# A change to a kernel

A Trainium2 kernel in raw Bass for eight cores. Each change is traced through the code before it is run; then its result is given, and at the end why.

## The inputs

From the reference program:

~~~python
kernel_name = 'mk_seq_postln_d1_jaxref_1024_d17573'
def setup_inputs(seed: int = 0):
    np.random.seed(seed)
    _w = jnp.asarray
    def _L0_attn_setup():
        import math
        import jax, jax.numpy as jnp
        import numpy as np
        DIM = 1024
        HID = 2048
        QKD = 128
        GSZ = 256
        NUM_BUCKETS = 32
        MAX_DIST = 128
        def _rel_pos_bias(rel_emb):
            pos = jnp.arange(GSZ)
            n = -(pos[None, :] - pos[:, None])
            nb = NUM_BUCKETS // 2
            ret = (n < 0).astype(jnp.int32) * nb
            n = jnp.abs(n)
            max_exact = nb // 2
            is_small = n < max_exact
            val_large = max_exact + (jnp.log(jnp.maximum(n, 1).astype(jnp.float32) / max_exact) / math.log(MAX_DIST / max_exact) * (nb - max_exact)).astype(jnp.int32)
            val_large = jnp.minimum(val_large, nb - 1)
            bucket = ret + jnp.where(is_small, n, val_large)
            return rel_emb[bucket, 0] * QKD ** 0.5
        key = jax.random.key(seed)
        ks = jax.random.split(key, 10)
        return {'x': jax.random.normal(ks[0], (4, 4096, DIM), dtype=jnp.float32), 'norm_g': jnp.ones((DIM,), jnp.float32), 'norm_b': jnp.zeros((DIM,), jnp.float32), 'W_h': 0.02 * jax.random.normal(ks[1], (DIM, HID * 2), jnp.float32), 'b_h': jnp.zeros((HID * 2,), jnp.float32), 'W_qk': 0.02 * jax.random.normal(ks[2], (DIM, QKD), jnp.float32), 'b_qk': jnp.zeros((QKD,), jnp.float32), 'qk_gamma': 1.0 + 0.02 * jax.random.normal(ks[3], (4, QKD), jnp.float32), 'qk_beta': jnp.zeros((4, QKD), jnp.float32), 'rel_emb': 0.02 * jax.random.normal(ks[4], (NUM_BUCKETS, 1), jnp.float32), 'W_o': 0.02 * jax.random.normal(ks[5], (HID, DIM), jnp.float32), 'b_o': jnp.zeros((DIM,), jnp.float32)}
    _L0_attn_in = _L0_attn_setup()
    def _L0_ffn_setup():
        import jax, jax.numpy as jnp
        import numpy as np
        HIDDEN = 1024
        INTER = 4096
        key = jax.random.key(seed)
        k1, k2, k3, k4, k5 = jax.random.split(key, 5)
        hidden_states = jax.random.normal(k1, (4, 2048, HIDDEN), dtype=jnp.float32)
        W1 = jax.random.normal(k2, (HIDDEN, INTER), dtype=jnp.float32) * (1.0 / np.sqrt(HIDDEN))
        b1 = jax.random.normal(k3, (INTER,), dtype=jnp.float32) * 0.02
        W2 = jax.random.normal(k4, (INTER, HIDDEN), dtype=jnp.float32) * (1.0 / np.sqrt(INTER))
        b2 = jax.random.normal(k5, (HIDDEN,), dtype=jnp.float32) * 0.02
        return {'hidden_states': hidden_states, 'W1': W1, 'b1': b1, 'W2': W2, 'b2': b2}
    _L0_ffn_in = _L0_ffn_setup()
    _d = {
        "L0_attn_x": _L0_attn_in["x"],
        "L0_attn_norm_g": _L0_attn_in["norm_g"],
        "L0_attn_norm_b": _L0_attn_in["norm_b"],
        "L0_attn_W_h": _L0_attn_in["W_h"],
        "L0_attn_b_h": _L0_attn_in["b_h"],
        "L0_attn_W_qk": _L0_attn_in["W_qk"],
        "L0_attn_b_qk": _L0_attn_in["b_qk"],
        "L0_attn_qk_gamma": _L0_attn_in["qk_gamma"],
        "L0_attn_qk_beta": _L0_attn_in["qk_beta"],
        "L0_attn_rel_emb": _L0_attn_in["rel_emb"],
        "L0_attn_W_o": _L0_attn_in["W_o"],
        "L0_attn_b_o": _L0_attn_in["b_o"],
        "L0_ffn_W1": _L0_ffn_in["W1"],
        "L0_ffn_b1": _L0_ffn_in["b1"],
        "L0_ffn_W2": _L0_ffn_in["W2"],
        "L0_ffn_b2": _L0_ffn_in["b2"],
    }
    _x0 = _d["L0_attn_x"]
    _d["L0_attn_x"] = jax.random.normal(jax.random.fold_in(jax.random.key(seed), 1), (8, 4096, 1024), dtype=_x0.dtype)
    del _x0
    return _d
~~~

## The kernel

This version passes the check below. Parts that the changes do not touch are left out, as marked.

~~~python
import numpy as np
import ml_dtypes
import concourse.bass as bass
import concourse.mybir as mybir
from concourse.bass_utils import run_bass_kernel_spmd
F32 = mybir.dt.float32
BF16 = mybir.dt.bfloat16
AF = mybir.ActivationFunctionType
ALU = mybir.AluOpType
DM = 1024
HID = 2048
QKD = 128
# ... lines 13 to 18 left out
NB = 8
# ... lines 20 to 29 left out
def unit_at(t, s):
    if t >= 8:
        return 4 * t + s
    return t // 4 * 8 + s * 4 + t % 4 if s < 2 else s * 8 + t
# ... lines 34 to 43 left out
def block_at(slot_of, u):
    for b in range(NB):
# ... lines 46 to 48 left out
def build_program():
    nc = bass.Bass("TRN2", target_bir_lowering=False, dynamic_dma_scratch_size=4096)
# ... lines 51 to 68 left out
    nf_sp = dtmp("nf_sp", [NB, 128, 4096], BF16)
    v_sp = dtmp("v_sp", [NT, 128, HID], BF16)
    hd_sp = dtmp("hd_sp", [NB, 128, 1536], BF16)
# ... lines 72 to 107 left out
    gated = at("gated", o, 16 * 512, BF16)
    gsum = at("gsum", o + 16384, 3 * 1024, BF16)
# ... lines 110 to 127 left out
    w1_at = wg_at + [o + 65536 + 7168 * k for k in range(3)] + [wo_at + 7168 * k for k in range(4)] + [o]
    w1 = [at(f"w1s{k}", w1_at[k], 3584, BF16) for k in range(16)]
    xs = [at("xs0", o + 32768, 7 * 2048, BF16), at("xs1", o + 87040, 7 * 2048, BF16)]
    h1st = at("h1st", o + 8192, 2 * 4096, BF16)
    snp = at("snp", o + 24576, 512, F32)
    snu3 = at("snu3", o + 26624, 512, F32)
    snu2 = at("snu2", o + 28672, 2 * 512, F32)
    b2 = at("b2s", o + 61440, 1024, F32)
    w2_at = [o + 32768 + 7168 * k for k in range(4)] + w1_at[:12]
    w2 = [at(f"w2s{k}", w2_at[k], 3584, BF16) for k in range(16)]
    g0_at = [o + 115712, o + 119808, o + 123904, wo_at + 28672, 68608, 72704, 76800]
    hg = [[at(f"hg0{q}", g0_at[q], 2048, BF16) for q in range(7)],
          [at(f"hg1{q}", o + 87040 + 4096 * q, 2048, BF16) for q in range(7)]]
    x3_at = [80896, 84992, o, o + 4096] + [o + 8192 + 4096 * k for k in range(4)]
    x3 = [at(f"x3{k}", x3_at[k], 1024, F32) for k in range(8)]
    pb = []
    for i in range(8):
        pb.append(nc.alloc_psum_tensor(f"pb{i}", [128, 512], F32))
    pT = pb[6][:, 0:256].bitcast(BF16)
    pT7 = pb[7][:, 0:256].bitcast(BF16)
    def sem(name):
        return nc.alloc_semaphore(name)
    def sems(name, n):
        return [nc.alloc_semaphore(f"{name}{i}") for i in range(n)]
    d_prm, d_id, d_wqk, d_row = (sem(n) for n in ("d_prm", "d_id", "d_wqk", "d_row"))
    d_x = sems("d_x", XR)
    d_wv = sems("d_wv", 2)
    d_bv = sems("d_bv", 2)
    d_wgo = sems("d_wgo", 4)
    d_nf = sems("d_nf", 4)
    d_nfb = sem("d_nfb")
    d_vst = sems("d_vst", 3)
    d_hst = sems("d_hst", 2)
    d_hr = sems("d_hr", 2)
    d_v = sem("d_v")
    d_xr = sems("d_xr", 4)
    d_x2o = sems("d_x2o", 4)
    d_x2bo = sems("d_x2bo", 2)
    d_wc = sems("d_wc", 8)
    d_w12 = sems("d_w12", 8)
    d_xs = sems("d_xs", 4)
    d_h1o = sems("d_h1o", 2)
    d_hg = sems("d_hg", 2)
    d_x2r = sems("d_x2r", 4)
    d_out = sems("d_out", 4)
# ... lines 173 to 179 stand in the diff
    def ring(t, n):
        return t % n, t // n
    def wt(eng, s, v):
        if v > 0:
            eng.wait_ge(S[s] if isinstance(s, str) else s, v)
    def bn_stats(ve, src, k):
        c = (k % 4) * 12
        wt(ve, "s_mv", k - 3)
        ve.bn_stats(bnst[:, c:c + 6], src[:, 0:512]).then_inc(S["s_bn"], 1)
        ve.bn_stats(bnst[:, c + 6:c + 12], src[:, 512:1024]).then_inc(S["s_bn"], 1)
        ve.wait_ge(S["s_bn"], 2 * k + 2)
        wt(ve, "s_nm", k - 7)
        m = (k % 8) * 2
        ve.bn_aggr(mv[:, m:m + 2], bnst[:, c:c + 12]).then_inc(S["s_mv"], 1)
    def rs_chain(gp, k):
        j, m = k % 8, (k % 8) * 2
        gp.wait_ge(S["s_mv"], k + 1)
        if k >= NT + 8:
            wt(gp, "s_x2f", min(k - NT - 7, NT))
            wt(gp, "s_no3", k - 2 * NT - 7)
        gp.tensor_scalar(veps[:, j:j + 1], mv[:, m + 1:m + 2], EPS, None, ALU.add).then_inc(S["s_ve"], 1)
        gp.wait_ge(S["s_ve"], k + 1)
        gp.tensor_tensor(rstd[:, j:j + 1], veps[:, j:j + 1], mhalf[:], ALU.pow).then_inc(S["s_rs"], 1)
        gp.wait_ge(S["s_rs"], k + 1)
        gp.tensor_scalar(nmr[:, j:j + 1], mv[:, m:m + 1], rstd[:, j:j + 1], -1.0, ALU.mult, ALU.mult).then_inc(S["s_nm"], 1)
    def tile3(g, j):
        return 8 * (g // 4) + 4 * j + g % 4
    def nfm_tok(t, c):
        b, i = divmod(t, 4)
        o_ = b % 4 * 4096 + c * 512 + i * 128
        return nfr[:, o_:o_ + 128]
    def nfr_free(eng, t):
        if t >= 16 and t % 4 == 0:
            b = t // 4 - 4
            eng.wait_ge(S["s_vmm"], unit_at(4 * b + 3, 3) + 1)
            eng.wait_ge(d_nf[b % 4], 16)
    def wo_q(k, q):
# ... lines 217 to 222 stand in the diff
    def emit_sync(sy):
        def load_bv(s):
            if s >= 2:
                sy.wait_ge(d_bv[s % 2], 16)
            sy.dma_start(out=bv[:, s * 512:(s + 1) * 512],
                         in_=bass.AP(bv_h.tensor, s * 512, [[0, 128], [1, 512]])).then_inc(d_bv[s % 2], 16)
        def load_x(t):
            i, n = ring(t, XR)
            wt(sy, "s_n0", t - 2 if t < 8 else t - XR + 1)
            sy.dma_start(out=xt[:, i * 1024:(i + 1) * 1024], in_=x_h[t * 128:(t + 1) * 128, :]).then_inc(d_x[i], 16)
        def store_nf(b):
            sy.wait_ge(S["s_nfa"], 4 * b + 4)
            sy.wait_ge(S["s_nfd"], 4 * b + 4)
            i = b % 4
            sy.dma_start(out=nf_sp[b, :, :], in_=nfr[:, i * 4096:(i + 1) * 4096]).then_inc(d_nf[i], 16)
        def store_v(q):
            i, n = ring(q, 3)
            sy.wait_ge(S["s_vsi"], 4 * q + 4)
            src = vst[:, i * 2048:(i + 1) * 2048]
            if q < 8:
                t0, s = unit(4 * q)
                dst = bass.AP(v_sp.tensor, t0 * 128 * HID + s * 512, [[HID, 128], [128 * HID, 4], [1, 512]])
            else:
                dst = v_sp[q, :, :]
            sy.dma_start(out=dst, in_=src).then_inc(d_vst[i], 16)
        def store_h(b):
            i, n = ring(b, 2)
            sy.wait_ge(S["s_hd"], b + 1)
            sy.dma_start(out=hd_sp[b, :, :], in_=hst[:, i * 1536:(i + 1) * 1536]).then_inc(d_hst[i], 16)
        def load_nfb(b):
            sy.wait_ge(d_nf[b % 4], 16 * (b // 4 + 1))
            sy.dma_start(out=nfb[:], in_=nf_sp[b, :, :]).then_inc(d_nfb, 16)
        def load_heads(b):
            i, n = ring(b, 2)
            wt(sy, d_hst[i], 16 * (b // 2 + 1))
            sy.dma_start(out=hring[i][:], in_=hd_sp[b, :, :]).then_inc(d_hr[i], 16)
        def load_v(t):
            i = t % 4
            sy.dma_start(out=vb[:, i * 2048:(i + 1) * 2048], in_=v_sp[t, :, :]).then_inc(d_v, 16)
        for t in range(3):
            load_x(t)
        for u in range(0, NU + 6):
            for t in range(3, NT):
                if t_slot(t - 5 if t >= 5 else 0) == u:
# ... lines 267 to 273 left out
            for b in range(NB):
# ... lines 275 to 278 left out
            if u == 119:
                sy.wait_ge(S["s_T"], NT)
                load_heads(0)
                sy.wait_ge(S["s_vmm"], unit_at(19, 3) + 1)
                wt(sy, d_nf[0], 32)
# ... lines 284 to 288 left out
        sy.wait_ge(S["s_vmm"], NU)
        sy.wait_ge(S["s_vad"], NU)
        sy.wait_ge(S["s_lkv"], NU)
        sy.wait_ge(S["s_hd"], NB)
        sy.wait_ge(S["s_lkT"], NB)
# ... lines 294 to 300 left out
        def store_x2(t):
            i = t % 4
            sy.wait_ge(S["s_x2bf"], t + 1)
            sy.dma_start(out=x2b_sp[t * 128:(t + 1) * 128, :],
                         in_=x2bf[:, t % 2 * 1024:(t % 2 + 1) * 1024]).then_inc(d_x2bo[t % 2], 16)
            sy.wait_ge(S["s_x2f"], t + 1)
            sy.dma_start(out=x2_sp[t * 128:(t + 1) * 128, :], in_=xr[:, i * 1024:(i + 1) * 1024]).then_inc(d_x2o[i], 16)
        def load_xs(p, q):
# ... lines 309 to 312 left out
            dst = bass.AP(xs[p % 2], q * 2048, [[7 * 2048, 128], [512, 4], [1, 512]])
# ... lines 314 to 320 left out
        sy.dma_start(out=bo[:], in_=bass.AP(bo_h.tensor, 0, [[0, 128], [1, 1024]])).then_inc(d_row, 16)
        sy.wait_ge(d_nf[3], 32)
# ... lines 323 to 325 left out
        for b in range(NB):
# ... lines 327 to 332 left out
            sy.wait_ge(S["s_gp3"], 8 * b + 8)
            if b + 1 < NB:
                sy.wait_ge(S["s_nfs"], 4 * b + 4)
                load_nfb(b + 1)
                sy.wait_ge(S["s_q"], 16 * b + 16)
                for t in range(4 * b + 4, 4 * b + 8):
                    load_v(t)
                if b + 2 < NB:
                    load_heads(b + 2)
            else:
# ... lines 343 to 345 left out
                sy.wait_ge(S["s_god"], 8 * NB)
                sy.wait_ge(S["s_gev"], 8 * NB)
# ... lines 348 to 351 left out
            if b + 1 < NB:
                load_xr(4 * b + 4)
            store_x2(4 * b + 1)
            if b + 1 < NB:
                load_xr(4 * b + 5)
        sy.wait_ge(S["s_wo"], 14 * NB)
# ... lines 358 to 362 left out
        sy.dma_start(out=b2[:], in_=bass.AP(b2_h.tensor, 0, [[0, 128], [1, 1024]])).then_inc(d_row, 16)
        def store_h1(r):
# ... lines 365 to 368 left out
            dst = bass.AP(h1_sp.tensor, 4 * p * 4 * 262144 + j * 256, [[2048, 128], [262144, 16], [1, 256]])
            sy.dma_start(out=dst, in_=bass.AP(h1st, i * 4096, [[8192, 128], [256, 16], [1, 256]])).then_inc(d_h1o[i], 16)
# ... lines 371 to 433 left out
    def emit_gpsimd(gp):
# ... lines 435 to 441 left out
        def norm0(t):
# ... lines 443 to 448 left out
            gp.tensor_scalar(n0[:, (t % 2) * 1024:(t % 2 + 1) * 1024], xt[:, i * 1024:(i + 1) * 1024],
                             rstd[:, j:j + 1], nmr[:, j:j + 1], ALU.mult, ALU.add).then_inc(S["s_n0"], 1)
        def heads(b):
            i, n = ring(b, 2)
            gp.wait_ge(S["s_qks"], b + 1)
            gp.wait_ge(S["s_init"], 1)
            wt(gp, "s_lkT", b)
            gp.tensor_scalar(lkfm[:], qkf[:], gs[:, 3:4], bs[:, 3:4], ALU.mult, ALU.add).then_inc(S["s_lk"], 1)
            if n:
                wt(gp, d_hst[i], 16 * n)
            for k, h in ((0, 0), (1, 2)):
                gp.tensor_scalar(hst[:, i * 1536 + k * 512:i * 1536 + (k + 1) * 512], qkf[:],
                                 gs[:, h:h + 1], bs[:, h:h + 1], ALU.mult, ALU.add)
            gp.tensor_scalar(hst[:, i * 1536 + 1024:i * 1536 + 1536], qkf[:],
                             gs[:, 1:2], bs[:, 1:2], ALU.mult, ALU.add).then_inc(S["s_hd"], 1)
        def sums_left(w, n, sem_, k):
            q = lambda i: w[:, 512 * i:512 * i + 512]
            if k == 0:
                gp.tensor_tensor(q(4), q(3), q(2), ALU.add).then_inc(sem_, 1)
            elif k == 1:
                gp.wait_ge(sem_, 4 * n + 1)
                gp.tensor_tensor(q(3), q(0), q(3), ALU.subtract).then_inc(sem_, 1)
            elif k == 2:
                gp.tensor_tensor(q(5), q(4), q(0), ALU.subtract).then_inc(sem_, 1)
            else:
                gp.wait_ge(sem_, 4 * n + 3)
                gp.tensor_tensor(q(6), q(1), q(5), ALU.subtract).then_inc(sem_, 1)
        for t in range(NT):
            norm0(t)
            if t == 0:
                gp.dma_start(out=wqk[:], in_=wqk_h[:, :]).then_inc(d_wqk, 16)
            if t in (1, 4, 6):
                load_wv((1, 4, 6).index(t) + 1)
            if t % 4 == 1 and t >= 5:
                heads(t // 4 - 1)
            if 8 <= t < 16:
                wt(gp, d_wgo[t % 4], 16 * ((t - 8) // 4))
                gp.dma_start(out=wgs[t - 8][:, 0:2048], in_=wg_h[t - 8, :, :]).then_inc(d_wgo[t % 4], 16)
            if 17 <= t < 25:
                k = t - 17
                gp.wait_ge(d_wgo[k % 4], 16 * (k // 4 + 2))
                gp.dma_start(out=wos[k][:], in_=wo_h[k, :, :]).then_inc(d_wgo[k % 4], 16)
            if 12 <= t < 28:
                n, h = divmod(t - 12, 2)
                gp.wait_ge(d_wgo[n % 4], 16 * (n // 4 + 1))
                for k in (2 * h, 2 * h + 1):
                    sums_left(wgs[n], n, S["s_wgs"], k)
        heads(7)
# ... lines 497 to 518 stand in the diff
            gp.wait_ge(d_hst[i], 64)
            gp.wait_ge(d_nf[2 + i], 32)
        for k in range(6):
            gp.wait_ge(d_wgo[k % 4], 16 * (k // 4 + 3))
            gp.tensor_tensor(wo_q(k, 4), wo_q(k, 3), wo_q(k, 0), ALU.subtract).then_inc(S["s_wotp"], 1)
            gp.wait_ge(S["s_wotp"], 4 * k + 1)
            gp.tensor_tensor(wo_q(k, 5), wo_q(k, 2), wo_q(k, 4), ALU.subtract).then_inc(S["s_wotp"], 1)
            gp.tensor_tensor(wo_q(k, 3), wo_q(k, 2), wo_q(k, 3), ALU.subtract).then_inc(S["s_wotp"], 1)
            gp.wait_ge(S["s_wotp"], 4 * k + 3)
            gp.tensor_tensor(wo_q(k, 6), wo_q(k, 1), wo_q(k, 5), ALU.subtract).then_inc(S["s_wotp"], 1)
        def sums_w1(k):
            gp.wait_ge(d_w12[k % 8], 16 * (k // 8 + 1))
            for i in range(4):
                sums_left(w1[k], k, S["s_w1s"], i)
        def sums_w2(k):
            q = lambda i: w2[k][:, 512 * i:512 * i + 512]
            gp.wait_ge(d_w12[k % 8], 16 * (k // 8 + 3))
            gp.tensor_tensor(q(4), q(3), q(0), ALU.subtract).then_inc(S["s_w2s"], 1)
            gp.wait_ge(S["s_w2s"], 4 * k + 1)
            gp.tensor_tensor(q(3), q(2), q(3), ALU.subtract).then_inc(S["s_w2s"], 1)
            gp.tensor_tensor(q(5), q(2), q(4), ALU.subtract).then_inc(S["s_w2s"], 1)
            gp.wait_ge(S["s_w2s"], 4 * k + 3)
            gp.tensor_tensor(q(6), q(1), q(5), ALU.subtract).then_inc(S["s_w2s"], 1)
        def x_plus(t):
            i, n = ring(t, 4)
            if t == 0:
                gp.wait_ge(d_row, 32)
                gp.tensor_scalar(bo[:], bo[:], 0.5, None, ALU.mult).then_inc(S["s_initp"], 1)
                gp.wait_ge(S["s_initp"], 2)
            gp.wait_ge(d_xr[i], 16 * (n + 1))
            gp.tensor_tensor(xr[:, i * 1024:(i + 1) * 1024], xr[:, i * 1024:(i + 1) * 1024], bo[:],
                             ALU.add).then_inc(S["s_xb"], 1)
        def x2(t):
            i, k = t % 4, (NT + t) % 8
            v = xr[:, i * 1024:(i + 1) * 1024]
            rs_chain(gp, NT + t)
            gp.wait_ge(S["s_nm"], NT + t + 1)
            wt(gp, d_x2bo[t % 2], 16 * (t // 2))
            if t == 0:
                gp.wait_ge(d_vst[1], 16 * 11)
                gp.wait_ge(d_vst[2], 16 * 10)
            gp.tensor_scalar(x2bf[:, t % 2 * 1024:(t % 2 + 1) * 1024], v, rstd[:, k:k + 1], nmr[:, k:k + 1],
                             ALU.mult, ALU.add).then_inc(S["s_x2bf"], 1)
            gp.wait_ge(S["s_x2bf"], t + 1)
            gp.tensor_scalar(v, v, rstd[:, k:k + 1], nmr[:, k:k + 1], ALU.mult, ALU.add).then_inc(S["s_x2f"], 1)
        def cast_w(k):
            src, dst = (w1_h, w1_sp) if k < 16 else (w2_h, w2_sp)
            wt(gp, d_wc[k % 8], 16 * (k // 8))
            gp.dma_start(out=dst[k % 16, :, :], in_=src[k % 16, :, :]).then_inc(d_wc[k % 8], 16)
        for b in range(NB):
            for t in range(4 * b, 4 * b + 4):
                if t < 28:
# ... lines 571 to 577 stand in the diff
            sums_w1(k)
            if k:
                x2(27 + k)
        for k in range(5, 16):
            sums_w1(k)
        for k in range(12, 16):
            gp.wait_ge(S["s_p3"], 4 * k - 30)
            cast_w(16 + k)
        for k in range(16):
            sums_w2(k)
        def add_b2(g):
            gp.wait_ge(d_x2r[g % 4], 32 * (g // 4 + 1))
            for j in range(2):
                i = (2 * g + j) % 8
                gp.tensor_tensor(x3[i][:], x3[i][:], b2[:], ALU.add).then_inc(S["s_b2"], 1)
        gp.wait_ge(d_row, 48)
        add_b2(0)
        for g in range(16):
            if g + 1 < 16:
                add_b2(g + 1)
            for j in range(2):
                rs_chain(gp, 2 * NT + 2 * g + j)
    def emit_tensor(te):
        def transposes(t):
            te.wait_ge(S["s_n0"], t + 1)
            if t == 0:
                te.wait_ge(d_id, 16)
            wt(te, "s_nfa", t)
            wt(te, "s_nfd", t)
            j = (t % 2) * 1024
            for c in range(8):
                dst = pT[:, c * 128:(c + 1) * 128] if c < 4 else pT7[:, (c - 4) * 128:(c - 3) * 128]
                mm = te.transpose(dst, n0[:, j + c * 128:j + (c + 1) * 128], ident[:])
            mm.then_inc(S["s_T"], 1)
        def qk(b):
            te.wait_ge(d_wqk, 16)
            n = 1 + max(t for t in range(NT) if t_slot(t) <= qk_slot(b))
            wt(te, "s_nfa", n)
            wt(te, "s_nfd", n)
            for c in range(8):
                o_ = b % 4 * 4096 + c * 512
                mm = te.matmul(pb[7][:], wqk[:, c * 128:(c + 1) * 128], nfr[:, o_:o_ + 512],
                               start=(c == 0), stop=(c == 7))
            mm.then_inc(S["s_qk"], 1)
        def lk_transpose(b):
# ... lines 623 to 626 left out
        def v_unit(u):
# ... lines 628 to 637 left out
            mm.then_inc(S["s_vmm"], 1)
# ... lines 639 to 646 left out
        def sim(k):
            b, g = divmod(k, 2)
            wt(te, d_hr[b % 2], 16 * (b // 2 + 1))
            if k == 0:
                te.wait_ge(S["s_qks"], NB)
                te.wait_ge(S["s_nfd"], NT)
            wt(te, "s_sma", k)
# ... lines 654 to 660 left out
            mm.then_inc(S["s_sim"], 1)
        for u in range(NU):
            for t in tiles_at(u):
                for b in range(NB):
# ... lines 665 to 689 left out
        def prodg(bank, n, qa, qb, first, last_):
            for c in range(4):
                w_ = qa * 512 + c * 128
                mm = te.matmul(bank[:, 0:256], wgs[n][:, w_:w_ + 128], g_rhs(c, qb),
                               start=(first and c == 0), stop=(last_ and c == 3), skip_group_check=True)
# ... lines 695 to 700 left out
        def g_p3(N):
            te.wait_ge(S["s_gc22"], N + 1)
            prodg(gate_c(N), N % 8, 6, 2, False, True).then_inc(S["s_gp3"], 1)
        def quad_mm(b, e, k):
            if k == 0:
                te.wait_ge(d_v, 64 * (b + 1))
                te.wait_ge(S["s_att"], 2 * b + 2)
# ... lines 708 to 710 left out
            if e % 2:
                wt(te, "s_god", 8 * b + e // 2)
            else:
                wt(te, "s_gev", 8 * b + e // 2)
# ... lines 715 to 723 left out
            mm.then_inc(S["s_q"], 1)
        def prodo(bank, b, j, qa, qb, first, last_):
            for k in range(8):
                if qa < 4:
                    odd, tile = ((1, 0), (0, 0), (0, 1), (1, 1))[qa]
                    o_ = (2 * k + odd) * 512 + (2 * j + tile) * 128
                    left = gated[:, o_:o_ + 128]
                else:
                    left = gsum[:, (qa - 4) * 1024 + k * 128:(qa - 4) * 1024 + (k + 1) * 128]
                if b == 0 and j == 0:
                    te.wait_ge(d_wgo[k % 4], 16 * (k // 4 + 3))
                    if qb >= 3 and k >= 6:
                        te.wait_ge(S["s_wotd"], 4 * (k - 6) + 4)
                    elif qb >= 3:
                        te.wait_ge(S["s_wotp"], 4 * k + 4)
                if j == 0 and qa < 2:
                    te.wait_ge(S["s_god" if qa == 0 else "s_gev"], 8 * b + k + 1)
                mm = te.matmul(bank[:], left, wo_q(k, qb), start=(first and k == 0), stop=(last_ and k == 7),
                               skip_group_check=True)
            mm.then_inc(S["s_wo"], 1)
        for b in range(NB):
            R = 14 * b
            for n in range(9):
                N = 8 * b + n
                A, B, C = pb[4 + n % 2], pb[2 if N else 6], gate_c(N)
                if n < 8:
                    if n == 0:
                        te.wait_ge(d_nfb, 16 * (b + 1))
# ... lines 752 to 756 left out
                    if b and n < 2:
                        te.wait_ge(S["s_r"], R - 7 if n == 0 else R)
                    prodg(A, n, 0, 0, True, False).then_inc(S["s_gp1"], 1)
                    if N == 0:
                        for u in range(NU - LAG, NU - 4):
                            linkv_unit(u)
                        te.wait_ge(S["s_lkt"], NB)
                        te.wait_ge(S["s_nfa"], NT)
                    wt(te, "s_gc11", N)
                    if n == 0 and b:
                        te.wait_ge(S["s_r"], R - 5)
                    if N == 1:
                        te.wait_ge(S["s_lbd"], 2)
                    prodg(B, n, 1, 1, True, True).then_inc(S["s_gp2"], 1)
                    if N == 0:
                        for u in range(NU - 4, NU):
                            linkv_unit(u)
                if n:
                    g_p4(N - 1)
                    quad_mm(b, 2 * n - 1, 2 * (n - 1))
                if n < 8:
                    te.wait_ge(S["s_gnp"], N + 1)
                    if n == 0:
                        te.wait_ge(S["s_nfs"], 4 * b + 2)
                    prodg(A, n, 5, 5, False, False).then_inc(S["s_gp6"], 1)
                if n:
                    g_p3(N - 1)
                if n < 8:
                    wt(te, "s_gc12", N - 1)
                    if n == 0 and b:
                        te.wait_ge(S["s_r"], R - 1)
                    if N == 0:
                        te.wait_ge(S["s_sma"], 2)
                    if N == 1:
                        te.wait_ge(S["s_gc11"], 1)
                    prodg(C, n, 4, 4, True, False).then_inc(S["s_gp5"], 1)
                if n:
                    quad_mm(b, 2 * n - 2, 2 * (n - 1) + 1)
                if n < 8:
                    te.wait_ge(S["s_gnu2"], N + 1)
                    if n == 0:
                        te.wait_ge(S["s_nfs"], 4 * b + 4)
                    prodg(A, n, 3, 3, False, False).then_inc(S["s_gp7"], 1)
                if n in (2, 4) and b + 1 < NB:
                    sim(2 * b + 1 + n // 2)
            for j in range(2):
                R = 14 * b + 7 * j
                A, B, C = pb[4 + j], pb[2], pb[3]
                wt(te, "s_gs21", 8 * b + 7 + j)
                prodo(A, b, j, 0, 0, True, False)
                if j == 0:
                    te.wait_ge(S["s_gc11"], 8 * b + 8)
# ... lines 809 to 815 stand in the diff
                    te.wait_ge(S["s_gc12"], 8 * b + 7)
                else:
# ... lines 818 to 827 stand in the diff
        def prod1(bank, n, qa, qb, first, last_):
            a, x = w1[n % 16], xs[n // 16 % 2]
            for c in range(4):
                mm = te.matmul(bank[:], a[:, qa * 512 + c * 128:qa * 512 + (c + 1) * 128],
                               x[:, qb * 2048 + c * 512:qb * 2048 + (c + 1) * 512],
                               start=(first and c == 0), stop=(last_ and c == 3), skip_group_check=True)
            return mm
        def p4(n):
            te.wait_ge(S["s_nu3"], n + 1)
            prod1(pb[4 + n % 2], n, 2, 6, False, True).then_inc(S["s_p4"], 1)
        def p3(n):
            te.wait_ge(S["s_c22"], n + 1)
            prod1(pb[6 + n % 2], n, 6, 2, False, True).then_inc(S["s_p3"], 1)
        for n in range(64):
            A, B, C = pb[4 + n % 2], pb[n % 2], pb[6 + n % 2]
            if n == 0:
                te.wait_ge(S["s_gc12"], 8 * NB)
                te.wait_ge(S["s_att"], 2 * NB)
                te.wait_ge(S["s_god"], 8 * NB)
                te.wait_ge(S["s_gev"], 8 * NB)
            p, k = divmod(n, 16)
            if n < 2:
                te.wait_ge(S["s_r"], 14 * NB - 7 + 7 * n)
            if n < 16:
                te.wait_ge(S["s_w1s"], 4 * n + 4)
            if k == 0:
                for q in range(4):
                    te.wait_ge(d_xs[q], 16 * (p + 1))
            wt(te, "s_c21", n - 1)
            prod1(A, n, 0, 0, True, False).then_inc(S["s_p1"], 1)
            wt(te, "s_c11", n - 1)
            prod1(B, n, 1, 1, True, True).then_inc(S["s_p2"], 1)
            if n:
                p4(n - 1)
            te.wait_ge(S["s_np"], n + 1)
            if k == 0:
                te.wait_ge(S["s_xsum"], 4 * p + 2)
            prod1(A, n, 5, 5, False, False).then_inc(S["s_p6"], 1)
            if n:
                p3(n - 1)
            wt(te, "s_c12", n - 1)
            prod1(C, n, 4, 4, True, False).then_inc(S["s_p5"], 1)
            te.wait_ge(S["s_nu2"], n + 1)
            if k == 0:
                te.wait_ge(S["s_xsum"], 4 * p + 4)
# ... lines 873 to 875 left out
        def prod2(bank, g, qa, qb, first, last_):
            h = hg[g % 2][qa]
            for k in range(16):
                if g == 0 and first:
# ... lines 880 to 882 left out
                mm = te.matmul(bank[:], h[:, k * 128:(k + 1) * 128], w2[k][:, qb * 512:(qb + 1) * 512],
                               start=(first and k == 0), stop=(last_ and k == 15), skip_group_check=True)
            return mm
        for g in range(16):
            A, B, C, D = pb[2 + g % 2], pb[g % 2], pb[6 + g % 2], pb[4 + g % 2]
            if g == 0:
                te.wait_ge(S["s_r"], 14 * NB)
# ... lines 890 to 906 left out
    def emit_scalar(sc):
# ... lines 908 to 931 left out
        def snap_gnp(N):
            sc.wait_ge(S["s_gp1"], N + 1)
            wt(sc, "s_gc11", N)
            if N == 0:
                for i in range(2, 4):
                    sc.wait_ge(d_nf[i], 32)
# ... lines 938 to 951 left out
        def silu21(N):
            sc.wait_ge(S["s_gp4"], N + 1)
            wt(sc, "s_god", N)
# ... lines 955 to 960 left out
        for b in range(NB):
# ... lines 962 to 979 left out
        def h1_q(n, q):
            return bass.AP(h1st, (n // 2 % 2) * 4096 + q * 256 + (n % 2) * 128, [[8192, 128], [1024, 4], [1, 128]])
# ... lines 982 to 1004 left out
    def emit_vector(ve):
# ... lines 1006 to 1014 left out
        def nfm_evict(t):
            ve.wait_ge(S["s_T"], t + 1)
            nfr_free(ve, t)
            for c in range(4, 8):
                a = ve.tensor_scalar(nfm_tok(t, c), pT7[:, (c - 4) * 128:(c - 3) * 128],
                                     prm[:, P_NG + c:P_NG + c + 1], prm[:, P_NB + c:P_NB + c + 1],
                                     ALU.mult, ALU.add)
            a.then_inc(S["s_nfd"], 1)
        def attn_add(k):
            ve.wait_ge(S["s_sim"], k + 1)
            wt(ve, "s_att", k)
            if k == 0:
                ve.wait_ge(S["s_init"], 2)
            ve.tensor_tensor(sims[:], pb[7][:], biasT[:], ALU.add).then_inc(S["s_sma"], 1)
        def attn_sq(k):
            b, g = divmod(k, 2)
            ve.wait_ge(S["s_sma"], k + 1)
            if b >= 2:
                wt(ve, "s_q", 16 * (b - 1))
            if k == 2:
                ve.wait_ge(d_nf[3], 32)
            ve.scalar_tensor_tensor(attnT[b % 2][:, g * 512:(g + 1) * 512], sims[:], 0.0, sims[:],
                                    ALU.max, ALU.mult).then_inc(S["s_att"], 1)
        for t in range(3):
            stats_a(t)
        for u in range(NU):
# ... lines 1041 to 1047 left out
            if (b := block_at(lkt_slot, u)) is not None:
                ve.wait_ge(S["s_lkT"], b + 1)
                if b >= 2:
                    wt(ve, "s_lkv", unit_at(4 * (b - 2) + 3, 3) + 1)
# ... lines 1052 to 1055 left out
            ve.wait_ge(S["s_vmm"], u + 1)
            wt(ve, "s_vsi", u - 2)
            ve.tensor_tensor(vtmp[:, (u % 3) * 512:(u % 3 + 1) * 512], pb[4 + u % 2][:],
                             bv[:, s * 512:(s + 1) * 512], ALU.add).then_inc(S["s_vad"], 1)
            if u in (122, 125):
                attn_add((u - 122) // 3)
            if u in (123, 126):
                attn_sq((u - 123) // 3)
        def c11g(N):
            ve.wait_ge(S["s_gp2"], N + 1)
            ve.wait_ge(S["s_gnp"], N + 1)
            wt(ve, "s_gev", N - 1)
            ve.tensor_tensor(g1[:, N % 2 * 512:N % 2 * 512 + 256], pb[2 if N else 6][:, 0:256], gnp[:],
                             ALU.add).then_inc(S["s_gc11"], 1)
        def c12g(N):
            ve.wait_ge(S["s_gp3"], N + 1)
            ve.wait_ge(S["s_gnu2"], N + 1)
            ve.tensor_tensor(g1[:, N % 2 * 512 + 256:(N % 2 + 1) * 512], pb[6 if N % 2 else 3 if N else 7][:, 0:256],
                             gnu2[:, N % 2 * 256:(N % 2 + 1) * 256], ALU.add).then_inc(S["s_gc12"], 1)
        def c22g(N):
            ve.wait_ge(S["s_gp5"], N + 1)
            ve.wait_ge(S["s_gnu3"], N + 1)
            ve.tensor_tensor(g2[:, 256:512], pb[6 if N % 2 else 3 if N else 7][:, 0:256], gnu3[:], ALU.add).then_inc(S["s_gc22"], 1)
        def product_odd(N):
            e = 2 * (N % 8) + 1
            ve.wait_ge(S["s_q"], 2 * N + 1)
            ve.wait_ge(S["s_gs21"], N + 1)
            ve.tensor_tensor(gated[:, e * 512:(e + 1) * 512], pb[1][:], g2[:], ALU.mult).then_inc(S["s_god"], 1)
        def product_even(N):
            e = 2 * (N % 8)
            ve.wait_ge(S["s_q"], 2 * N + 2)
            ve.wait_ge(S["s_gs1"], N + 1)
            ve.tensor_tensor(gated[:, e * 512:(e + 1) * 512], pb[0][:], g1[:, N % 2 * 512:(N % 2 + 1) * 512],
                             ALU.mult).then_inc(S["s_gev"], 1)
        def wo_sums(k, h):
            if h == 0:
                ve.wait_ge(d_wgo[k % 4], 16 * (k // 4 + 3))
                if k == 6:
                    ve.wait_ge(S["s_vsi"], NU)
                    for i in range(2):
                        ve.wait_ge(d_hst[i], 64)
                ve.tensor_tensor(wo_q(k, 4), wo_q(k, 3), wo_q(k, 0), ALU.subtract).then_inc(S["s_wotd"], 1)
                ve.wait_ge(S["s_wotd"], 4 * k - 23)
                ve.tensor_tensor(wo_q(k, 5), wo_q(k, 2), wo_q(k, 4), ALU.subtract).then_inc(S["s_wotd"], 1)
            else:
# ... lines 1101 to 1129 stand in the diff
            bank, t, h, after = ((4 + j, ta, 0, 0), (2, ta, 0, 1), (4 + j, ta, 1, 0), (3, tb, 1, 0), (4 + j, tb, 1, 4),
                                 (3, ta, 1, 3), (4 + j, tb, 0, 0))[k]
            ve.wait_ge(S["s_wo"], R + k + 1)
            if k == 0:
                ve.wait_ge(S["s_xb"], tb + 1)
            if after:
                ve.wait_ge(S["s_r"], R + after)
            if k in (0, 2, 3, 6):
                ve.scalar_tensor_tensor(x_half(t, h), x_half(t, h), 2.0, pb[bank][:], ALU.mult,
                                        ALU.add).then_inc(S["s_r"], 1)
            else:
                ve.tensor_tensor(x_half(t, h), pb[bank][:], x_half(t, h), ALU.add).then_inc(S["s_r"], 1)
        def stats2(t):
            ve.wait_ge(S["s_r"], 7 * (t // 2) + 6 + t % 2)
            bn_stats(ve, xr[:, t % 4 * 1024:(t % 4 + 1) * 1024], NT + t)
        def x_sum(p, k):
            q = lambda i: xs[p % 2][:, 2048 * i:2048 * i + 2048]
            for i in ((3, 0), (2,), (), (1,))[k]:
                ve.wait_ge(d_xs[i], 16 * (p + 1))
            if k in (1, 3):
                ve.wait_ge(S["s_xsum"], 4 * p + k)
            o_, a_, b_ = ((4, 3, 0), (5, 2, 4), (3, 2, 3), (6, 1, 5))[k]
            ve.tensor_tensor(q(o_), q(a_), q(b_), ALU.subtract).then_inc(S["s_xsum"], 1)
        for b in range(NB):
            for n in range(9):
                N = 8 * b + n
                if n:
                    c22g(N - 1)
                if n < 8:
                    c11g(N)
                if N == 0:
                    ve.wait_ge(S["s_lkv"], NU)
                    ve.wait_ge(S["s_vsi"], NU)
                    ve.wait_ge(d_vst[2], 16 * 10)
                    for s in range(2, 4):
                        ve.tensor_copy(linkv[:, s * 512:(s + 1) * 512], pb[s][:]).then_inc(S["s_lbd"], 1)
                if n:
                    product_odd(N - 1)
                    c12g(N - 1)
                if b + 1 < NB and n in (3, 5):
                    attn_add(2 * b + 2 + n // 5)
                if b + 1 < NB and n in (4, 6):
                    attn_sq(2 * b + 2 + n // 6)
                if b == 0 and n in (1, 2, 7, 8):
                    wo_sums(6 + n // 7, (n + 1) % 2 if n < 3 else n - 7)
# ... lines 1175 to 1194 stand in the diff
            add_wo(b, 1, 1)
            add_wo(b, 1, 2)
            if b == NB - 1:
                x_sum(0, 0)
            add_wo(b, 1, 3)
            add_wo(b, 1, 4)
            if b == NB - 1:
                x_sum(0, 1)
            else:
                stats2(t + 1)
            add_wo(b, 1, 5)
            if b == NB - 1:
                x_sum(0, 2)
            else:
                stats2(t + 2)
            add_wo(b, 1, 6)
            if b == NB - 1:
                x_sum(0, 3)
                stats2(t + 1)
            else:
                stats2(t + 3)
        def h1_q(n, q):
            return bass.AP(h1st, (n // 2 % 2) * 4096 + q * 256 + (n % 2) * 128, [[8192, 128], [1024, 4], [1, 128]])
        def c11(n):
            r = n // 2
            ve.wait_ge(S["s_p2"], n + 1)
            ve.wait_ge(S["s_np"], n + 1)
            if r >= 2:
                wt(ve, d_h1o[r % 2], 16 * (r // 2))
            ve.tensor_tensor(h1_q(n, 0), pb[n % 2][:], snp[:], ALU.add).then_inc(S["s_c11"], 1)
        def c12(n):
            ve.wait_ge(S["s_p3"], n + 1)
            ve.wait_ge(S["s_nu2"], n + 1)
            ve.tensor_tensor(h1_q(n, 2), pb[6 + n % 2][:], snu2[:, (n % 2) * 512:(n % 2 + 1) * 512],
                             ALU.add).then_inc(S["s_c12"], 1)
        def c22(n):
            ve.wait_ge(S["s_p5"], n + 1)
            ve.wait_ge(S["s_nu3"], n + 1)
            ve.tensor_tensor(h1_q(n, 3), pb[6 + n % 2][:], snu3[:], ALU.add).then_inc(S["s_c22"], 1)
        def relu1(r):
            o_ = (r % 2) * 4096
            ve.wait_ge(S["s_c12"], 2 * r + 2)
            for lo, w in ((0, 256), (512, 512)):
                v = bass.AP(h1st, o_ + lo, [[8192, 128], [1024, 4], [1, w]])
                i_ = ve.tensor_scalar(v, v, 0.0, None, ALU.max)
            i_.then_inc(S["s_rl"], 1)
        def h_sum(g, k):
# ... lines 1242 to 1244 left out
            elif k != 1:
                wt(ve, "s_hsum", 4 * g + (1 if k == 2 else 3))
            o_, a_, b_, op = ((4, 3, 2, ALU.add), (3, 0, 3, ALU.subtract), (5, 4, 0, ALU.subtract),
                              (6, 1, 5, ALU.subtract))[k]
# ... lines 1249 to 1267 left out
        def add3(g, k):
# ... lines 1269 to 1276 left out
            ve.tensor_tensor(x_, pb[bank + g % 2][:], x_, ALU.add).then_inc(S["s_ad"], 1)
# ... lines 1278 to 1280 left out
        def norm3(g, j):
# ... lines 1282 to 1284 left out
            ve.tensor_scalar(x3[t % 8][:], x3[t % 8][:], mv[:, 2 * k:2 * k + 1], rstd[:, k:k + 1],
                             ALU.subtract, ALU.mult).then_inc(S["s_no3"], 1)
# ... lines 1287 to 1385 left out
~~~

## The check

Each version is built for the chip and then run in the instruction-level simulator with its race detector on. The run must end, and the outputs must be finite and agree with the reference within bounds. A version can fail by a data race, a semaphore race, a deadlock, NaN or inf, wrong values, a read of memory that it has not written, or a refusal by the build. The simulator fills memory that was never written with NaN and refuses most reads of bytes that still belong to an earlier tile.

## Change 1, to the kernel above

~~~diff
--- before.py
+++ after.py
@@ -173,7 +173,7 @@
     names = ("s_init s_initp s_bn s_mv s_ve s_rs s_nm s_n0 s_T s_nfa s_nfd s_vmm s_vad s_vsi s_lkv s_qk s_qks "
              "s_lk s_hd s_lkT s_lkt s_wgs s_nfs s_lba s_lbd "
              "s_gp1 s_gp2 s_gp4 s_gp6 s_gp3 s_gp5 s_gp7 s_gnp s_gnu2 s_gnu3 s_gc11 s_gc12 s_gc22 s_gs1 s_gs21 "
-             "s_q s_god s_gev s_sim s_sma s_att s_gsum s_wotp s_wotd s_wo s_r s_xb s_x2f s_x2bf "
+             "s_q s_god s_gev s_sim s_sma s_att s_gsum s_gsp s_wotp s_wotd s_wo s_r s_xb s_x2f s_x2bf "
              "s_w1s s_xsum s_p1 s_p2 s_p6 s_p5 s_p7 s_p4 s_p3 s_np s_nu2 s_nu3 s_c21 s_c11 s_c12 s_c22 s_rl "
              "s_w2s s_b2 s_hsum s_q1 s_q2 s_q6 s_q5 s_q7 s_q3 s_q4 s_ad s_no3").split()
     S = {n: sem(n) for n in names}
@@ -217,6 +217,11 @@
         if q < 4:
             return wos[k][:, q * 512:(q + 1) * 512]
         return wot[3 * k + q - 4][:]
+    def g_quarter(j, q):
+        odd, tile = ((1, 0), (0, 0), (0, 1), (1, 1))[q]
+        return bass.AP(gated, odd * 512 + (2 * j + tile) * 128, [[8192, 128], [1024, 8], [1, 128]])
+    def g_sum(i):
+        return bass.AP(gsum, (i - 4) * 1024, [[3072, 128], [128, 8], [1, 128]])
     def x_half(t, h):
         o_ = t % 4 * 1024 + h * 512
         return xr[:, o_:o_ + 512]
@@ -497,22 +502,43 @@
         def quarter(q):
             c, h = q
             return bass.AP(nfb, c * 2048 + h * 256, [[4096, 128], [512, 4], [1, 256]])
-        def nf_sums(b):
+        def nf_sums(b, k):
             b11, b21, b12, b22 = (quarter(q) for q in ((0, 0), (1, 0), (0, 1), (1, 1)))
             r = lambda i: bass.AP(nfs, (i - 4) * 1024, [[3072, 128], [256, 4], [1, 256]])
-            gp.wait_ge(d_nfb, 16 * (b + 1))
-            if b == 0:
-                gp.wait_ge(S["s_vmm"], unit_at(23, 3) + 1)
-                gp.wait_ge(d_nf[1], 32)
+            if k == 0:
+                gp.wait_ge(d_nfb, 16 * (b + 1))
+                if b == 0:
+                    gp.wait_ge(S["s_vmm"], unit_at(23, 3) + 1)
+                    gp.wait_ge(d_nf[1], 32)
+                else:
+                    gp.wait_ge(S["s_gp3"], 8 * b)
+                gp.tensor_tensor(r(4), b12, b11, ALU.subtract).then_inc(S["s_nfs"], 1)
+            elif k == 1:
+                gp.wait_ge(S["s_nfs"], 4 * b + 1)
+                gp.tensor_tensor(r(5), b22, r(4), ALU.subtract).then_inc(S["s_nfs"], 1)
+            elif k == 2:
+                gp.tensor_tensor(b12, b22, b12, ALU.subtract).then_inc(S["s_nfs"], 1)
             else:
-                gp.wait_ge(S["s_gp3"], 8 * b)
-            gp.tensor_tensor(r(4), b12, b11, ALU.subtract).then_inc(S["s_nfs"], 1)
-            gp.wait_ge(S["s_nfs"], 4 * b + 1)
-            gp.tensor_tensor(r(5), b22, r(4), ALU.subtract).then_inc(S["s_nfs"], 1)
-            gp.tensor_tensor(b12, b22, b12, ALU.subtract).then_inc(S["s_nfs"], 1)
-            gp.wait_ge(S["s_nfs"], 4 * b + 3)
-            gp.tensor_tensor(r(6), b21, r(5), ALU.subtract).then_inc(S["s_nfs"], 1)
-        nf_sums(0)
+                gp.wait_ge(S["s_nfs"], 4 * b + 3)
+                gp.tensor_tensor(r(6), b21, r(5), ALU.subtract).then_inc(S["s_nfs"], 1)
+        def g_sums(b, k):
+            if k == 0:
+                gp.wait_ge(S["s_god"], 8 * b + 8)
+                gp.wait_ge(S["s_gev"], 8 * b + 8)
+                gp.wait_ge(S["s_wo"], 14 * b + 4)
+                gp.tensor_tensor(g_sum(4), g_quarter(1, 3), g_quarter(1, 2), ALU.add).then_inc(S["s_gsp"], 1)
+            elif k == 1:
+                gp.wait_ge(S["s_gsp"], 4 * b + 1)
+                gp.wait_ge(S["s_gsum"], 4 * b + 4)
+                gp.tensor_tensor(g_sum(5), g_sum(4), g_quarter(1, 0), ALU.subtract).then_inc(S["s_gsp"], 1)
+            elif k == 2:
+                gp.tensor_tensor(g_quarter(1, 3), g_quarter(1, 0), g_quarter(1, 3), ALU.subtract).then_inc(S["s_gsp"], 1)
+            else:
+                gp.wait_ge(S["s_gsp"], 4 * b + 2)
+                gp.wait_ge(S["s_wo"], 14 * b + 6)
+                gp.tensor_tensor(g_sum(6), g_quarter(1, 1), g_sum(5), ALU.subtract).then_inc(S["s_gsp"], 1)
+        for k in range(4):
+            nf_sums(0, k)
         gp.wait_ge(S["s_lkv"], NU)
         gp.wait_ge(S["s_vsi"], NU)
         for i in range(2):
@@ -571,7 +597,12 @@
                     cast_w(t)
                 x_plus(t)
             if b + 1 < NB:
-                nf_sums(b + 1)
+                nf_sums(b + 1, 0)
+            for k in range(4):
+                g_sums(b, k)
+            if b + 1 < NB:
+                for k in range(1, 4):
+                    nf_sums(b + 1, k)
                 for t in range(4 * b, 4 * b + 4):
                     x2(t)
         for k in range(5):
@@ -809,7 +840,7 @@
                 else:
                     te.wait_ge(S["s_r"], R - 5)
                 prodo(B, b, j, 1, 1, True, True)
-                te.wait_ge(S["s_gsum"], 8 * b + 4 * j + 2)
+                te.wait_ge(S["s_gsp" if j else "s_gsum"], 4 * b + 2)
                 te.wait_ge(S["s_r"], R + 1)
                 prodo(A, b, j, 5, 5, False, False)
                 if j == 0:
@@ -818,10 +849,10 @@
                     te.wait_ge(S["s_r"], R - 1)
                 prodo(C, b, j, 4, 4, True, False)
                 te.wait_ge(S["s_r"], R + 3)
-                te.wait_ge(S["s_gsum"], 8 * b + 4 * j + 3)
+                te.wait_ge(S["s_gsp" if j else "s_gsum"], 4 * b + 3)
                 prodo(A, b, j, 3, 3, False, False)
                 te.wait_ge(S["s_r"], R + 4)
-                te.wait_ge(S["s_gsum"], 8 * b + 4 * j + 4)
+                te.wait_ge(S["s_gsp" if j else "s_gsum"], 4 * b + 4)
                 prodo(C, b, j, 6, 2, False, True)
                 te.wait_ge(S["s_r"], R + 5)
                 prodo(A, b, j, 2, 6, False, True)
@@ -1101,29 +1132,19 @@
                 ve.tensor_tensor(wo_q(k, 3), wo_q(k, 2), wo_q(k, 3), ALU.subtract).then_inc(S["s_wotd"], 1)
                 ve.wait_ge(S["s_wotd"], 4 * k - 21)
                 ve.tensor_tensor(wo_q(k, 6), wo_q(k, 1), wo_q(k, 5), ALU.subtract).then_inc(S["s_wotd"], 1)
-        def g_quarter(j, q):
-            odd, tile = ((1, 0), (0, 0), (0, 1), (1, 1))[q]
-            return bass.AP(gated, odd * 512 + (2 * j + tile) * 128, [[8192, 128], [1024, 8], [1, 128]])
-        def g_sums(b, j, k):
-            d = lambda i: bass.AP(gsum, (i - 4) * 1024, [[3072, 128], [128, 8], [1, 128]])
-            q = lambda i: g_quarter(j, i)
-            first = 8 * b + 4 * j
+        def g_sums(b, k):
             if k == 0:
                 ve.wait_ge(S["s_god"], 8 * b + 8)
                 ve.wait_ge(S["s_gev"], 8 * b + 8)
-                if j:
-                    ve.wait_ge(S["s_wo"], 14 * b + 4)
-                ve.tensor_tensor(d(4), q(3), q(2), ALU.add).then_inc(S["s_gsum"], 1)
+                ve.tensor_tensor(g_sum(4), g_quarter(0, 3), g_quarter(0, 2), ALU.add).then_inc(S["s_gsum"], 1)
             elif k == 1:
-                ve.wait_ge(S["s_gsum"], first + 1)
-                ve.tensor_tensor(d(5), d(4), q(0), ALU.subtract).then_inc(S["s_gsum"], 1)
+                ve.wait_ge(S["s_gsum"], 4 * b + 1)
+                ve.tensor_tensor(g_sum(5), g_sum(4), g_quarter(0, 0), ALU.subtract).then_inc(S["s_gsum"], 1)
             elif k == 2:
-                ve.tensor_tensor(q(3), q(0), q(3), ALU.subtract).then_inc(S["s_gsum"], 1)
+                ve.tensor_tensor(g_quarter(0, 3), g_quarter(0, 0), g_quarter(0, 3), ALU.subtract).then_inc(S["s_gsum"], 1)
             else:
-                ve.wait_ge(S["s_gsum"], first + 2)
-                if j:
-                    ve.wait_ge(S["s_wo"], 14 * b + 6)
-                ve.tensor_tensor(d(6), q(1), d(5), ALU.subtract).then_inc(S["s_gsum"], 1)
+                ve.wait_ge(S["s_gsum"], 4 * b + 2)
+                ve.tensor_tensor(g_sum(6), g_quarter(0, 1), g_sum(5), ALU.subtract).then_inc(S["s_gsum"], 1)
         def add_wo(b, j, k):
             R = 14 * b + 7 * j
             ta, tb = 4 * b + 2 * j, 4 * b + 2 * j + 1
@@ -1175,20 +1196,16 @@
                 if n:
                     product_even(N - 1)
             t = 4 * b
-            g_sums(b, 0, 0)
+            g_sums(b, 0)
             add_wo(b, 0, 0)
-            g_sums(b, 0, 1)
+            g_sums(b, 1)
             add_wo(b, 0, 1)
-            g_sums(b, 0, 2)
-            g_sums(b, 0, 3)
+            g_sums(b, 2)
+            g_sums(b, 3)
             add_wo(b, 0, 2)
             add_wo(b, 0, 3)
-            g_sums(b, 1, 0)
             add_wo(b, 0, 4)
-            g_sums(b, 1, 1)
             add_wo(b, 0, 5)
-            g_sums(b, 1, 2)
-            g_sums(b, 1, 3)
             add_wo(b, 0, 6)
             add_wo(b, 1, 0)
             stats2(t)
~~~

### Trace

1. Hunks in order.
 - Names: `s_gsp` is added.
 - Shared helpers: `g_quarter(j, q)` (views of `gated`) and `g_sum(i)` (views of `gsum`) move to the outer scope.
 - GpSimd: `nf_sums` is split by `k`; a new `g_sums(b, k)` does the four j=1 sums on `gated`/`gsum`, counting `s_gsp`.
 - GpSimd main loop: `nf_sums(b+1, 0)`, the four `g_sums`, `nf_sums(b+1, 1..3)`, then `x2`.
 - TensorE: three waits become `s_gsp` for j=1 and `s_gsum` for j=0, at 4b+2, 4b+3, 4b+4.
 - VectorE: `g_sums` keeps only j=0, with `s_gsum` now 4 per block; four j=1 calls go.

2. Names and counts. `S` is built from `names`, so `s_gsp` exists. The names now total 84, and the printed `d_` semaphores are about 70, below the 256 on the core that the Trainium skill gives, of which some are reserved. Increments: VectorE gives `s_gsum` four per b, ending at 32; GpSimd gives `s_gsp` four per b, ending at 32. TensorE at b=0 waits 2, 3, 4 on each; at b=3, 14, 15, 16; at b=7, 30, 31, 32. All are reachable. Every printed use of `s_gsum` is converted; uses in left-out lines cannot be checked.

3. Shapes and legality. `g_quarter(1,3)` starts at 512+3*128 = 896, with 8 steps of 1024, 128 wide: the last element is 896+7168+127 = 8191, inside the row of 8192. `g_sum(6)` starts at 2048 and ends at 3071, inside 3072. All are SBUF bf16 with partition step one row; GpSimd touches no PSUM. `nf_sums` already uses such operands with add and subtract.

4. `g_sum(4)`, j=1. Can GpSimd overwrite it while j=0 still needs it? Its j=0 readers are VectorE's k=1 and TensorE's `prodo(C, b, j, 4, 4, ...)`. TensorE order per j is (0,0), (1,1), (5,5), (4,4), (3,3), (6,2), (2,6), so (4,4) is the fourth and `s_wo` 14b+4 is its completion. Before (5,5), TensorE waited `s_gsum` 4b+2, which means VectorE's k=1 finished. `gp.wait_ge(S["s_wo"], 14 * b + 4)` therefore covers both readers. For b=0 the value is 4, for b=7 it is 102.

5. `g_sum(5)`, j=1. Its j=0 readers are (5,5), the third product, and VectorE's k=3, which makes `g_sum(6)`. The first is covered by `s_wo` 14b+4. The second is covered by the new `gp.wait_ge(S["s_gsum"], 4 * b + 4)`. The read of GpSimd's own `g_sum(4)` is covered by `s_gsp` 4b+1.

6. `g_sum(6)`, j=1. TensorE reads the j=0 copy in (6,2), the sixth product; `s_wo` 14b+6 orders the overwrite. VectorE's write of that copy precedes it through `s_gsum` 4b+4. The read of `g_sum(5)` needs GpSimd's second increment. The wait is `s_gsp` 4b+2, with k=2's increment already issued: can k=2 supply the second count before k=1? Both are GpSimd instructions, and the skill says that engine's queue is strict FIFO and each Q7 core starts an instruction only after its share of the previous one. Completion requires all eight cores, so k=2 cannot complete before k=1. The semaphore wait also answers the skill's warning that consecutive Pool instructions are no barrier.

7. In-place `g_quarter(1,3)`. Earlier readers of the old bytes: GpSimd k=0, whose completion was waited for in k=1 (`s_gsp` 4b+1). TensorE reads these bytes only as qa=3, after `s_gsp` 4b+3. VectorE's k=2 writes `g_quarter(0,3)`, columns from 512+128 = 640, 128 wide per 1024; the j=1 piece is 896 to 1023, disjoint. The qa=0, 1, 2 quarters are never overwritten. The inputs are complete through `s_god` and `s_gev` 8b+8.

8. Next block reusing `gated` and `gsum`. VectorE once did the j=1 work itself; now GpSimd is the reader. `product_odd(8(b+1))` waits `s_q` 16b+17. That matmul is issued after block b's `prodo`, which waited `s_gsp` 4b+4 before (6,2); GpSimd's last access is therefore ordered before. Matmuls complete in program order by the skill, so TensorE's reads are finished too. The j=0 `g_sums(b+1, 0)` comes behind all those products, hence behind the old `gsum` readers.

9. Memory reused after b=7. `h1st` spans o+8192 to o+24576, over `gated` and `gsum` (end o+22528). `c11(0)` writes it after `s_p2` 1, which TensorE issues after the last `prodo`, hence after `s_gsp` 32. `w1[15]` sits at o; the printed `sy.wait_ge(S["s_wo"], 14 * NB)` would cover it, though the load itself lies in left-out lines. Its old need, TensorE done with `gated`, already implies `s_gsp` 32.

10. Deadlock. GpSimd reaches `g_sums(b, 0)` after `x_plus(4b..4b+3)` and `nf_sums(b+1, 0)`. The latter needs `d_nfb` 16(b+2), issued by sync after `s_gp3` 8b+8 and `s_nfs` 4b+4. Both precede `prodo` and need no j=1 sum. `s_wo` 14b+4 and 14b+6 need VectorE's j=0 sums, `add_wo(b,0,*)` and `s_xb`, which GpSimd has passed, but no j=1 sum of block b. TensorE's j=1 then gets `s_gsp`. The delayed `nf_sums(b+1, 1..3)` serve TensorE's next-block waits 4b+6 and 4b+8, later in program order. `x2(4b..)` stays behind; it needs `stats2`, whose `s_nm` waits reach only older tiles (k-7). At b=7 the `b + 1 < NB` guards skip both `nf_sums` parts, and `g_sums(7)` precedes `sums_w1`. VectorE reaches `x_sum(0, 0)` only after `add_wo(7,0,*)`, so no printed loop arises there.

11. `nf_sums` split. The first-part waits stay in k=0 (`d_nfb`, then `s_gp3` 8b or the b=0 pair). k=1 keeps 4b+1, so r(4) has read `b12` before k=2 overwrites it; k=3 keeps 4b+3. `s_nfs` still gains four per block. All visible callers pass k.

12. Removed VectorE waits: `s_wo` 14b+4 and 14b+6 guarded only the j=1 sums. `add_wo` has its own `s_wo` R+k+1, so PSUM reads keep their guard. The arithmetic is the same four expressions, bf16 in the same order, so the values agree.

13. Weighing. No printed line leaves a fault. The riskiest new access is GpSimd's overwrite of `g_sum(5)` while VectorE may still read the j=0 copy; `gp.wait_ge(S["s_gsum"], 4 * b + 4)` closes it. What remains is a left-out user of `s_gsum` with the old count, which would hang. The forecast is a pass.

Verdict before the run: it passes the check (chance of passing: 88 in 100).

### Result

The version passed the check.

## Why change 1 passed

A near version failed with a data race:

~~~text
RaceCondition: Single-core race (core 0)
WRITE(gsum_83) without proper synchronization with prior op READ(gsum_83) which is DVE instruction #433, but this WRITE is only synchronized with DVE instructions through #430.
Prior Instruction I-16972 : DVE TensorTensor out=[dt.bfloat16@gsum_83_set+2048:[[3072, 128], [1, 1024]]] in=[dt.bfloat16@gated_82_set:[[8192, 128], [1024, 8], [1, 128]], dt.bfloat16@gsum_83_set+1024:[[3072, 128], [1, 1024]]] op=AluOpType.subtract  update:S[s_gsum]++1
[cut]
~~~

From that version to this one:

~~~diff
--- before.py
+++ after.py
@@ -530,4 +530,5 @@
             elif k == 1:
                 gp.wait_ge(S["s_gsp"], 4 * b + 1)
+                gp.wait_ge(S["s_gsum"], 4 * b + 4)
                 gp.tensor_tensor(g_sum(5), g_sum(4), g_quarter(1, 0), ALU.subtract).then_inc(S["s_gsp"], 1)
             elif k == 2:
~~~

The riskiest place is GpSimd's new overwrite of `g_sum(5)`. For j=0, VectorE's last sum reads the same bytes: `ve.tensor_tensor(g_sum(6), g_quarter(0, 1), g_sum(5), ALU.subtract)`.

GpSimd's earlier `s_wo` 14b+4 does not cover that read. It marks the end of product (4,4). TensorE had by then waited for no VectorE increment later than `s_gsum` 4b+2, while VectorE's last sum brings `s_gsum` to 4b+4. The line `gp.wait_ge(S["s_gsum"], 4 * b + 4)` closes the gap.

The near version lacks exactly that line. Its message names the prior read: a DVE subtract writing `gsum` at +2048 and reading it at +1024, with `s_gsum` as its update. That is the `g_sum(6)` sum. The WRITE's instruction is cut off, but the one line that cured it is a wait on GpSimd, and GpSimd's write of the slice at +1024 is `g_sum(5)`. "Only synchronized with DVE instructions through #430" fits: likely #430 is sum k=1, followed by `add_wo(b, 0, 1)`, sum k=2, and sum k=3 as #433.

In the kernel before the change both sums ran on VectorE, where the wait on `s_gsum` for `first + 1`, 8b+5 for j=1, covered the earlier read. The deciding rule, from the message, is that a write on another engine needs a wait covering the earlier read.

On a chip. No chip run of this version is shown, and a pass in the simulator leaves that open.

The trace in hindsight. The forecast was right. Step 5 decided it: it separates the two old readers of `g_sum(5)`, gives the TensorE one to `s_wo` 14b+4 and the VectorE one to `s_gsum` 4b+4. The near version's race falls on that second pair. Step 3 has one false remark, which does not touch the verdict: `nf_sums` uses only `ALU.subtract`; in the kernel before the change the printed GpSimd adds of two tensors are in `sums_left`, `x_plus` and `add_b2`. Step 9 rested on left-out lines: the `w1[15]` load, and whether `o` keeps its value between the two groups of `at` calls. Step 2 left open an unprinted use of `s_gsum` with the old count of eight per block; the run ended and passed, so no such wait hung it.

To carry over. When part of a chain of sums that reuses one scratch buffer moves to another engine, list each earlier reader of every overwritten slice, the old engine's own reads included, and check that a wait covers the last of them on each engine; a semaphore from a third engine covers only that engine's own work and what it had itself waited for.
